# A change to a kernel

A Trainium2 kernel in raw Bass. Each change is traced through the code before it is run; then its result is given, and at the end why.

## The inputs

The reference program's inputs, by name, type and shape:

~~~text
x: float32 [8, 128, 128]
cond_8: float32 [8, 8]
L0_cond_W_base: float32 [128, 128]
L0_cond_b_base: float32 [128]
L0_cond_As: float32 [8, 16, 128]
L0_cond_Bs: float32 [8, 128, 16]
L0_ffn_router_w: float32 [8, 128]
L0_ffn_w1: float32 [8, 512, 128]
L0_ffn_b1: float32 [8, 512]
L0_ffn_w2: float32 [8, 128, 512]
L0_ffn_b2: float32 [8, 128]
L1_cond_W_up: float32 [8, 256, 128]
L1_cond_b_up: float32 [8, 256]
L1_cond_W_gate: float32 [8, 256, 128]
L1_cond_b_gate: float32 [8, 256]
L1_cond_W_down: float32 [8, 128, 256]
L1_cond_b_down: float32 [8, 128]
L1_ffn_Wg: float32 [128, 8]
L1_ffn_W1: float32 [8, 128, 512]
L1_ffn_b1: float32 [8, 512]
L1_ffn_W2: float32 [8, 512, 128]
L1_ffn_b2: float32 [8, 128]
~~~

## The kernel

This version passes the check below.

~~~python
from contextlib import ExitStack
import numpy as np
import concourse.bass as bass
from concourse import mybir
P = 128
T, C = 1024, 128
NC = T // P
E = 8
R = 16
F = 512
NF = F // P
FW = F + NF
H = 256
K = 2
LORA_SCALE = 32.0 / R
RING = 4
NB = K * T // P + E - 1
MIN_GROUPS = K * T // P // RING
MAX_GROUPS = -(-NB // RING)
NBP = MAX_GROUPS * RING
CAP = 256
NH = CAP // P
PAD = 4096
ROW = C + E
NJ = 8
STEPS = 9
NEG = -3.0e38
F32 = mybir.dt.float32
BF16 = mybir.dt.bfloat16
I32 = mybir.dt.int32
I16 = mybir.dt.int16
U32 = mybir.dt.uint32
ALU = mybir.AluOpType
ACT = mybir.ActivationFunctionType
AX = mybir.AxisListType
_WIDTHS = [("ident", P), ("tri", P), ("iota", P), ("rev", E), ("pcol", 1), ("blk0", E), ("lt", E * E),
           ("dval", K * NC), ("cval", NC), ("digits", STEPS * NJ)]
_AT, _n = {}, 0
for _name, _w in _WIDTHS:
    _AT[_name] = (_n, _n + _w)
    _n += _w
CONSTS = _n
BO, RT, CR, WB, LA, BB = 0, P, P + E, P + 2 * E, 2 * P + 2 * E, 3 * P + 2 * E
FIRST = BB + 1
B2R, C2R, CNR = 0, E * C, 2 * E * C
ROWS = CNR + NC * E
WU, WG, WD, BU, BG, BD = 0, H, 2 * H, 3 * H, 3 * H + 2, 3 * H + 4
CW = 3 * H + 5
def constants():
    t = np.zeros((P, CONSTS), np.float32)
    p = np.arange(P)
    def put(name, v):
        a, b = _AT[name]
        t[:, a:b] = v
    put("ident", np.eye(P))
    put("tri", p[:, None] < p[None, :])
    put("iota", p[None, :])
    put("rev", E - np.arange(E)[None, :])
    put("pcol", p[:, None])
    put("blk0", P * np.arange(E)[None, :])
    e = np.arange(E)
    put("lt", (e[None, :] < e[:, None]).reshape(1, -1))
    k, c = np.meshgrid(np.arange(K), np.arange(NC), indexing="ij")
    put("dval", (P * c + T * k - PAD).reshape(1, -1))
    put("cval", P * np.arange(NC)[None, :])
    put("digits", (np.arange(NJ)[None, :] * 0.5 / NJ ** np.arange(STEPS)[:, None]).reshape(1, -1))
    return t
def adaln_moe(nc, xT, x, first, second, rows, w1, w2, cond_w, gate_w, v1, c1, v2, consts, out):
    with ExitStack() as ctx:
        def sb(name, shape, dt=F32):
            return ctx.enter_context(nc.sbuf_tensor(name, shape, dt))
        def sem(name):
            return ctx.enter_context(nc.semaphore(name))
        rows0 = nc.dram_tensor("rows0", (T, C), F32).ap()
        rows1 = nc.dram_tensor("rows1", (T, ROW), F32).ap()
        picked = nc.dram_tensor("picked", (K * T, C), F32).ap()
        bank = [ctx.enter_context(nc.psum_tensor(f"bank{i}", [P, 512], F32)) for i in range(8)]
        xT_sb = sb("xT_sb", [P, T])
        x_sb = sb("x_sb", [P, NC, C])
        first_sb = sb("first_sb", [P, FIRST])
        bT_sb = first_sb[:, BO:BO + E * R]
        rt_sb = first_sb[:, RT:RT + E]
        cr_sb = first_sb[:, CR:CR + NC]
        wb_sb = first_sb[:, WB:WB + C]
        a_sb = first_sb[:, LA:LA + C]
        bb_sb = first_sb[:, BB:BB + 1]
        b_sb = sb("b_sb", [P, C])
        w1_sb = sb("w1_sb", [P, E * FW])
        w2_sb = sb("w2_sb", [P, E * NF * C])
        b2_sb = sb("b2_sb", [P, E * C])
        cw_sb = sb("cw_sb", [P, NC, CW])
        gw_sb = sb("gw_sb", [P, E])
        v1_sb = sb("v1_sb", [P, E, F])
        c1_sb = sb("c1_sb", [P, E * NF])
        v2_sb = sb("v2_sb", [P, E, NF, C])
        c2b_sb = sb("c2b_sb", [P, E, C])
        cst = sb("cst", [P, CONSTS])
        rows_in = v2_sb[0:1].rearrange("p e f c -> p (e f c)")[:, 0:ROWS]
        b2_row = rows_in[:, B2R:B2R + E * C]
        c2b_row = rows_in[:, C2R:C2R + E * C]
        crow = rows_in[:, CNR:CNR + NC * E].rearrange("p (b e) -> p b e", e=E)
        def const(name):
            a, b = _AT[name]
            return cst[:, a:b]
        tri = sb("tri", [P, P], BF16)
        iota = sb("iota", [P, P], BF16)
        ones = sb("ones", [P, P], BF16)
        cr2 = sb("cr2", [P, NC])
        m1s = sb("m1s", [P, NC, E])
        gmat = sb("gmat", [P, 2, NC, E])
        bsc = sb("bsc", [P, T])
        w_eff = sb("w_eff", [P, T])
        c_tok = sb("c_tok", [P, NC, C])
        lg = sb("lg", [P, NC, E])
        lg2 = sb("lg2", [P, NC, E])
        eq = sb("eq", [P, NC, E])
        top = sb("top", [P, K, NC])
        mr = sb("mr", [P, NC])
        sel = sb("sel", [P, K, NC, E])
        mask = sb("mask", [P, NC, E], BF16)
        nbig = sb("nbig", [P, E, E])
        nblk = sb("nblk", [P, E])
        before = sb("before", [P, E, E])
        cblk = sb("cblk", [P, E])
        cinc = sb("cinc", [P, E])
        base = sb("base", [P, E])
        pos = sb("pos", [P, NC, E])
        psel = sb("psel", [P, K, NC, E])
        posk = sb("posk", [P, K * NC], I16)
        blk = sb("blk", [P, K * NC], I16)
        loc = sb("loc", [P, K * NC], I16)
        slot1h = sb("slot1h", [P, P, K * NC], BF16)
        blk1h = sb("blk1h", [P, K * NC, NBP], BF16)
        blkv = sb("blkv", [P, K * NC, 2, NBP], BF16)
        idxf = sb("idxf", [P, NBP])
        sidx = sb("sidx", [P, NBP], I32)
        gidx = sb("gidx", [P, NBP], I32)
        bexp = sb("bexp", [1, NBP, E])
        bexf = sb("bexf", [1, NBP])
        bexi = sb("bexi", [1, NBP], I32)
        nall = sb("nall", [1, 1], I32)
        more = sb("more", [1, 1], I32)
        shifted = sb("shifted", [P, NC, E])
        expd = sb("expd", [P, NC, E])
        zsum = sb("zsum", [P, NC])
        dif2 = sb("dif2", [P, NC])
        scrap = sb("scrap", [P, 1])
        wt = sb("wt", [P, K, NC])
        den = sb("den", [P, NC])
        den2 = sb("den2", [P, NC])
        xs = sb("xs", [P, RING, C])
        xsT = sb("xsT", [P, 2, P])
        w1_now = sb("w1_now", [P, 2, FW])
        hT = sb("hT", [P, 2, F])
        y0 = sb("y0", [P, NBP, C])
        got = sb("got", [P, K, NC, C])
        xa = bsc[:].rearrange("p (c d) -> p c d", c=NC)
        cols0 = y0[:, 0:NC].rearrange("p c d -> p (c d)").bitcast(BF16).rearrange("p (s i) -> p s i", i=K * NC)
        cols1 = xT_sb[:].bitcast(BF16).rearrange("p (s i) -> p s i", i=K * NC)
        x1 = c_tok
        carg = sb("carg", [1, NC, E])
        cmax = sb("cmax", [1, NC])
        cexp = sb("cexp", [1, NC], I32)
        x1T = sb("x1T", [P, 2, P])
        su = sb("su", [P, 2, 2, P])
        hid = sb("hid", [P, 2, 2, P])
        dT = w_eff
        row = sb("row", [P, NC, ROW])
        th = sb("th", [P, NC, E])
        sc = sb("sc", [P, NC, E])
        tau = sb("tau", [P, E])
        thr = sb("thr", [P, NJ, E])
        cmp_ = sb("cmp", [P, NC, NJ * E], BF16)
        reach = sb("reach", [P, NJ, E])
        gteq = sb("gteq", [P, 2, NC * E], BF16)
        pe_ = sb("pe_", [P, NC, E])
        pg_ = sb("pg_", [P, NC, E])
        past = sb("past", [P, NC, E])
        posi = sb("posi", [P, NC * E], I16)
        half = sb("half", [P, NC * E], I16)
        loc1 = sb("loc1", [P, E, NC], I16)
        one1 = slot1h[:].rearrange("p s i -> p (s i)").rearrange("p (r s c) -> p r s c", r=2, c=NC)
        hlf1h = sb("hlf1h", [P, NC * E, NH], BF16)
        hlfv = sb("hlfv", [P, NC, E, 2, NH], BF16)
        idx1 = sb("idx1", [P, E * NH], I32)
        xg = sb("xg", [P, E * NH, ROW])
        xgT = sb("xgT", [P, 2, CAP])
        h1T = sb("h1T", [P, 2, NF, CAP])
        yb = sb("yb", [P, 2, NH, C])
        y1 = sb("y1", [P, 2, NH, C])
        in_first, in_xT, in_const, in_second, in_w1, in_w2, in_x, in_cw = (sem(n) for n in (
            "in_first", "in_xT", "in_const", "in_second", "in_w1", "in_w2", "in_x", "in_cw"))
        in_gw, in_v, in_rows, spread = sem("in_gw"), sem("in_v"), sem("in_rows"), sem("spread")
        dve = sem("dve_steps")
        consts_ready = sem("consts_ready")
        cexp_ready = sem("cexp_ready")
        cr2_ready, m1_ready, m1s_ready, g_ready, gmat_ready, logits = (sem(n) for n in (
            "cr2_ready", "m1_ready", "m1s_ready", "g_ready", "gmat_ready", "logits"))
        bsc_ready, w_summed, w_eff_ready, cols_ready = (sem(n) for n in (
            "bsc_ready", "w_summed", "w_eff_ready", "cols_ready"))
        projected, c_tok_ready, rows0_written = sem("projected"), sem("c_tok_ready"), sem("rows0_written")
        mask_ready, prefix, onehots, slots = (sem(n) for n in ("mask_ready", "prefix", "onehots", "slots"))
        idx_ready, bexp_ready, shift_ready, exp_ready = (sem(n) for n in (
            "idx_ready", "bexp_ready", "shift_ready", "exp_ready"))
        gathered = [sem(f"gathered_{q}") for q in range(RING)]
        x_turned, xsT_ready, w1_now_ready, h_ready, hT_ready, y_ready, y_kept, scattered, xa_ready = (
            sem(n) for n in ("x_turned", "xsT_ready", "w1_now_ready", "h_ready", "hT_ready",
                             "y_ready", "y_kept", "scattered", "xa_ready"))
        PIECES = [(0, 1), (1, 4), (4, NC)]
        got_in = [sem(f"got_in_{h}") for h in range(len(PIECES))]
        x1_ready, x1_turned, x1T_ready, upgate, silu_ready, hid_ready, down, dT_ready = (sem(n) for n in (
            "x1_ready", "x1_turned", "x1T_ready", "upgate", "silu_ready", "hid_ready", "down", "dT_ready"))
        d_turned, row_ready, logits1, tanh_ready, sc_ready, rows1_written, out_init = (sem(n) for n in (
            "d_turned", "row_ready", "logits1", "tanh_ready", "sc_ready", "rows1_written", "out_init"))
        cmp_ready, counted, gteq_ready, prefix1, onehot1, slots1, idx1_ready = (sem(n) for n in (
            "cmp_ready", "counted", "gteq_ready", "prefix1", "onehot1", "slots1", "idx1_ready"))
        gathered1 = [sem(f"gathered1_{e}") for e in range(E)]
        added = [sem(f"added_{e}") for e in range(E)]
        xg_turned, xgT_ready, h1_ready, h1T_ready, y1_ready, y1_kept, y1_sent = (sem(n) for n in (
            "xg_turned", "xgT_ready", "h1_ready", "h1T_ready", "y1_ready", "y1_kept", "y1_sent"))
        AHEAD = 4
        GATHERS_AHEAD = 6
        def run_blocks(eng, groups, stages):
            def step(k, q, first, last=0):
                for i, work in stages:
                    if first >= i >= last:
                        work(k - i, (q - i) % RING, first - i)
            for k in range(RING):
                step(k, k, k)
            with eng.Fori(1, groups) as g:
                for q in range(RING):
                    step(RING * g + q, q, NBP)
            for j in range(max(i for i, _ in stages)):
                step(groups * RING + j, j, NBP, last=j + 1)
        block = ctx.enter_context(nc.Block())
        @block.sync
        def _(sp):
            def load(dst, src, s):
                sp.dma_start(dst, src).then_inc(s, 16)
            load(first_sb[:], first, in_first)
            load(xT_sb[:], xT, in_xT)
            load(cst[:], consts, in_const)
            load(b_sb[:], second, in_second)
            load(rows_in, rows, in_rows)
            load(w1_sb[:], w1, in_w1)
            W2H = E * NF * C // 2
            load(w2_sb[:, 0:W2H], w2[:, 0:W2H], in_w2)
            for g in range(2):
                sp.wait_ge(c_tok_ready, g + 1)
                load(rows0.rearrange("(c p) d -> p c d", p=P)[:, 4 * g:4 * g + 4], c_tok[:, 4 * g:4 * g + 4],
                     rows0_written)
            load(w2_sb[:, W2H:], w2[:, W2H:], in_w2)
            def load_cond(b):
                e = sp.value_load(cexp[0:1, b:b + 1], min_val=0, max_val=E - 1)
                load(cw_sb[:, b], cond_w[bass.ds(e, 1)].rearrange("o p w -> (o p) w"), in_cw)
            load(gw_sb[:], gate_w, in_gw)
            load(c1_sb[:], c1, in_gw)
            sp.wait_ge(cexp_ready, 1)
            sp.wait_ge(spread, 2)
            for e in range(E):
                sp.wait_ge(x_turned, 2 * e + 1)
                load_cond(e)
                sp.wait_ge(x_turned, 2 * e + 2)
                load(v1_sb[:, e], v1[:, e * F:(e + 1) * F], in_v)
                load(v2_sb[:, e].rearrange("p f c -> p (f c)"), v2[:, e * NF * C:(e + 1) * NF * C], in_v)
            load(x_sb[:], x.rearrange("(c p) d -> p c d", p=P), in_x)
            groups = sp.value_load(more[0:1, 0:1], min_val=0, max_val=MAX_GROUPS - MIN_GROUPS) + MIN_GROUPS
            sp.wait_ge(scattered, groups * (16 * RING))
            for h, (c0, c1_) in enumerate(PIECES):
                for k in range(K):
                    load(got[:, k, c0:c1_], picked.rearrange("(k c p) d -> k p c d", p=P, k=K)[k, :, c0:c1_], got_in[h])
            sp.wait_ge(x1_ready, NC)
            load(out.rearrange("(c p) d -> p c d", p=P), x1[:], out_init)
            sp.wait_ge(row_ready, NC)
            sp.wait_ge(sc_ready, 1)
            load(rows1.rearrange("(c p) d -> p c d", p=P), row[:], rows1_written)
        @block.gpsimd
        def _(pool):
            pool.wait_ge(in_rows, 16)
            pool.partition_broadcast(b2_sb[:], b2_row).then_inc(spread, 1)
            pool.partition_broadcast(c2b_sb[:].rearrange("p e c -> p (e c)"), c2b_row).then_inc(spread, 1)
            pool.wait_ge(idx_ready, 1)
            pool.wait_ge(rows0_written, 32)
            groups = pool.value_load(more[0:1, 0:1], min_val=0, max_val=MAX_GROUPS - MIN_GROUPS) + MIN_GROUPS
            def rows_at(idx, i):
                return bass.IndirectOffsetOnAxis(ap=idx[:, i:i + 1].bitcast(U32), axis=0)
            def gather(b):
                if b >= RING:
                    pool.wait_ge(x_turned, b - RING + 1)
                pool.indirect_dma_start(out=xs[:, b % RING], out_offset=None, in_=rows0,
                                        in_offset=rows_at(gidx, b)).then_inc(gathered[b % RING], 16)
            def scatter(b):
                pool.wait_ge(y_kept, b + 1)
                pool.indirect_dma_start(out=picked, out_offset=rows_at(sidx, b), in_=y0[:, b], in_offset=None,
                                        bounds_check=K * T - 1, oob_is_err=False).then_inc(scattered, 16)
            LAG = 6
            def move_group(g):
                for b in range(RING * g, RING * g + RING):
                    gather(b)
                    if b >= LAG:
                        scatter(b - LAG)
            def move_rest(g):
                def last():
                    for b in range(RING * g - LAG, RING * g):
                        scatter(b)
                if g == MAX_GROUPS:
                    last()
                    return
                with pool.If(groups > g):
                    move_group(g)
                    move_rest(g + 1)
                with pool.Else():
                    last()
            for g in range(MIN_GROUPS):
                move_group(g)
            move_rest(MIN_GROUPS)
            def gather1(e):
                pool.wait_ge(idx1_ready, e + 1)
                for h in range(NH):
                    i = e * NH + h
                    pool.indirect_dma_start(out=xg[:, i], out_offset=None, in_=rows1,
                                            in_offset=rows_at(idx1, i)).then_inc(gathered1[e], 16)
            def add(e):
                pool.wait_ge(y1_kept, e + 1)
                if e:
                    pool.wait_ge(added[e - 1], 16 * NH)
                for h in range(NH):
                    i = e * NH + h
                    pool.indirect_dma_start(out=out, out_offset=rows_at(idx1, i), in_=y1[:, e % 2, h],
                                            in_offset=None, compute_op=ALU.add).then_inc(added[e], 16)
            pool.wait_ge(rows1_written, 16)
            for e in range(GATHERS_AHEAD):
                gather1(e)
            pool.wait_ge(out_init, 16)
            for e in range(E):
                add(e)
                if e + GATHERS_AHEAD < E:
                    gather1(e + GATHERS_AHEAD)
            pool.wait_ge(added[E - 1], 16 * NH)
        @block.tensor
        def _(pe):
            ident = const("ident")
            def keep_warm(out_bank, n):
                for _ in range(n):
                    pe.matmul(out_bank[:], ones[:], ones[:].unsqueeze(1).to_broadcast([P, 4, P]), start=True, stop=True)
            pe.wait_ge(consts_ready, 1)
            keep_warm(bank[7], 6)
            pe.wait_ge(in_first, 16)
            pe.matmul(bank[0][:, 0:E], bT_sb, rt_sb, start=True, stop=True).then_inc(m1_ready, 1)
            keep_warm(bank[7], 1)
            rt_all = rt_sb.unsqueeze(1).to_broadcast([P, NC, E])
            pe.matmul(bank[1][:, 0:NC * E], wb_sb, rt_all, start=True, stop=False)
            pe.wait_ge(m1s_ready, 1)
            pe.matmul(bank[1][:, 0:NC * E], a_sb, m1s[:].rearrange("p b e -> p (b e)"), start=False, stop=True)
            pe.matmul(bank[1][:, NC * E:2 * NC * E], bb_sb.to_broadcast([P, P]), rt_all, start=True, stop=True).then_inc(g_ready, 1)
            keep_warm(bank[7], 1)
            pe.wait_ge(in_const, 16)
            four_idents = ident.unsqueeze(1).to_broadcast([P, 4, P])
            pe.matmul(bank[2][:], wb_sb, four_idents, start=True, stop=False)
            pe.wait_ge(in_xT, 16)
            pe.wait_ge(gmat_ready, 1)
            for c in range(NC):
                mm = pe.matmul(bank[4][:, E * c:E * c + E], xT_sb[:, P * c:P * c + P], gmat[:, 0, c], start=True, stop=True)
            mm.then_inc(logits, 1)
            pe.matmul(bank[3][:], wb_sb, four_idents, start=True, stop=False)
            def sum_weights(g):
                pe.wait_ge(bsc_ready, 4 * g + 4)
                pe.matmul(bank[2 + g][:], a_sb, bsc[:, 512 * g:512 * g + 512], start=False, stop=True).then_inc(w_summed, 1)
            def project(g):
                pe.wait_ge(w_eff_ready, g + 1)
                for c in range(4 * g, 4 * g + 4):
                    mm = pe.matmul(bank[5 + g][:, P * (c % 4):P * (c % 4) + P], xT_sb[:, P * c:P * c + P],
                                   w_eff[:, P * c:P * c + P], start=True, stop=True)
                mm.then_inc(projected, 1)
            def running_counts(out_ap, m, width):
                pe.matmul(out_ap[:, 0:width], tri[:], m[:, 0:width], start=True, stop=True)
                for d in range(1, NC):
                    pe.matmul(out_ap[:, d * width:NC * width], ones[:], m[:, 0:(NC - d) * width],
                              start=(d == 1), stop=False)
                pe.matmul(out_ap[:, width:NC * width], tri[:], m[:, width:NC * width], start=False, stop=True)
            def totals(out_ap, m, width):
                for c in range(NC):
                    mm = pe.matmul(out_ap, ones[:], m[:, c * width:(c + 1) * width], start=(c == 0), stop=(c == NC - 1))
                return mm
            sum_weights(0)
            sum_weights(1)
            pe.wait_ge(mask_ready, 1)
            m0 = mask[:].rearrange("p c e -> p (c e)")
            running_counts(bank[7][:, 0:NC * E], m0, E)
            totals(bank[0][:, 0:E], m0, E).then_inc(prefix, 1)
            project(0)
            project(1)
            keep_warm(bank[3], 8)
            pe.wait_ge(onehots, 1)
            for i in range(K * NC):
                mm = pe.matmul(bank[1][:, 0:2 * NBP], slot1h[:, :, i], blkv[:, i].rearrange("p v b -> p (v b)"),
                               start=(i == 0), stop=(i == K * NC - 1))
            mm.then_inc(slots, 1)
            keep_warm(bank[0], 12)
            pe.wait_ge(bexp_ready, 1)
            groups = pe.value_load(more[0:1, 0:1], min_val=0, max_val=MAX_GROUPS - MIN_GROUPS) + MIN_GROUPS
            pe.wait_ge(in_w2, 32)
            def turn_x(k, q, n):
                pe.wait_ge(gathered[q], (k - q) * (16 // RING) + 16)
                if n >= 2:
                    pe.wait_ge(xsT_ready, k - 1)
                pe.transpose(bank[q % 2][:, 0:P], xs[:, q], ident).then_inc(x_turned, 1)
            def up(k, q, n):
                pe.wait_ge(w1_now_ready, k + 1)
                pe.wait_ge(xsT_ready, k + 1)
                if n >= 2:
                    pe.wait_ge(hT_ready, k - 1)
                for f in range(NF):
                    mm = pe.matmul(bank[2 + q % 2][:, P * f:P * f + P], w1_now[:, q % 2, P * f:P * f + P], xsT[:, q % 2],
                                   start=True, stop=True)
                mm.then_inc(h_ready, 1)
            def down0(k, q, n):
                e = pe.value_load(bexi[0:1, bass.ds(k, 1)], min_val=0, max_val=E - 1)
                pe.wait_ge(hT_ready, k + 1)
                if n >= 2:
                    pe.wait_ge(y_kept, k - 1)
                for f in range(NF):
                    mm = pe.matmul(bank[6 + q % 2][:, 0:C], hT[:, q % 2, P * f:P * f + P],
                                   w2_sb[:, bass.ds(e * (NF * C) + f * C, C)], start=(f == 0), stop=(f == NF - 1))
                mm.then_inc(y_ready, 1)
            run_blocks(pe, groups, [(0, turn_x), (1, up), (2, down0)])
            pe.wait_ge(scattered, groups * (16 * RING))
            keep_warm(bank[0], 12)
            pe.wait_ge(in_cw, 16 * NC)
            def turn_x1(b):
                pe.wait_ge(x1_ready, b + 1)
                if b >= 2:
                    pe.wait_ge(x1T_ready, b - 1)
                pe.transpose(bank[b % 2][:, 0:P], x1[:, b], ident).then_inc(x1_turned, 1)
            def up_gate(b):
                pe.wait_ge(x1T_ready, b + 1)
                if b >= 2:
                    pe.wait_ge(hid_ready, b - 1)
                for m in range(4):
                    mm = pe.matmul(bank[2 + b % 2][:, P * m:P * m + P], cw_sb[:, b, P * m:P * m + P], x1T[:, b % 2],
                                   start=True, stop=True)
                mm.then_inc(upgate, 1)
            def down1(b):
                pe.wait_ge(hid_ready, b + 1)
                if b >= 2:
                    pe.wait_ge(dT_ready, b - 1)
                for h in range(2):
                    mm = pe.matmul(bank[4 + b % 2][:, 0:P], cw_sb[:, b, WD + P * h:WD + P * h + P],
                                   hid[:, b % 2, h], start=(h == 0), stop=(h == 1))
                mm.then_inc(down, 1)
            def turn_d(b):
                pe.wait_ge(dT_ready, b + 1)
                if b >= 1:
                    pe.wait_ge(row_ready, b)
                pe.transpose(bank[6][:, 0:P], dT[:, P * b:P * b + P], ident).then_inc(d_turned, 1)
                mm = pe.matmul(bank[7][:, E * b:E * b + E], dT[:, P * b:P * b + P], gw_sb[:], start=True, stop=True)
                return mm
            pe.wait_ge(in_gw, 32)
            for b in range(NC + 3):
                if b < NC:
                    turn_x1(b)
                if 0 <= b - 1 < NC:
                    up_gate(b - 1)
                if 0 <= b - 2 < NC:
                    down1(b - 2)
                if 0 <= b - 3 < NC:
                    mm = turn_d(b - 3)
            mm.then_inc(logits1, 1)
            for s in range(STEPS):
                pe.wait_ge(cmp_ready, s + 1)
                for c in range(NC):
                    mm = pe.matmul(bank[0][:, 0:E * NJ], ones[:], cmp_[:, c], start=(c == 0), stop=(c == NC - 1))
                mm.then_inc(counted, 1)
            pe.wait_ge(gteq_ready, 1)
            running_counts(bank[2][:, 0:NC * E], gteq[:, 0], E)
            for d in range(NC):
                pe.matmul(bank[3][:, 0:NC * E], ones[:], gteq[:, 0, d * E:(d + 1) * E].unsqueeze(1).to_broadcast([P, NC, E]),
                          start=(d == 0), stop=False)
            for d in range(1, NC):
                pe.matmul(bank[3][:, d * E:NC * E], ones[:], gteq[:, 1, 0:(NC - d) * E], start=False, stop=False)
            pe.matmul(bank[3][:, 0:NC * E], tri[:], gteq[:, 1], start=False, stop=True).then_inc(prefix1, 1)
            def find_slots(e):
                pe.wait_ge(onehot1, e + 1)
                if e:
                    pe.wait_ge(idx1_ready, e)
                for c in range(NC):
                    mm = pe.matmul(bank[1][:, 0:2 * NH], one1[:, e % 2, :, c],
                                   hlfv[:, c, e].rearrange("p v h -> p (v h)"), start=(c == 0), stop=(c == NC - 1))
                mm.then_inc(slots1, 1)
            def turn_xg(e):
                pe.wait_ge(gathered1[e], 16 * NH)
                if e >= 1:
                    pe.wait_ge(xgT_ready, e)
                for h in range(NH):
                    mm = pe.transpose(bank[0][:, P * h:P * h + P], xg[:, e * NH + h, 0:C], ident)
                mm.then_inc(xg_turned, 1)
            def up1(e, h):
                pe.wait_ge(xgT_ready, e + 1)
                g = 2 * (e % 2) + h
                if e >= 2:
                    pe.wait_ge(h1T_ready, 4 * (e - 2) + 2 * h + 2)
                for f in range(2):
                    fc = 2 * h + f
                    mm = pe.matmul(bank[2 + g][:, CAP * f:CAP * f + CAP], v1_sb[:, e, P * fc:P * fc + P],
                                   xgT[:, e % 2], start=True, stop=True)
                mm.then_inc(h1_ready, 1)
            def down_e(e):
                pe.wait_ge(h1T_ready, 4 * (e + 1))
                if e >= 2:
                    pe.wait_ge(y1_ready, e - 1)
                for h in range(NH):
                    for f in range(NF):
                        mm = pe.matmul(bank[6 + e % 2][:, C * h:C * h + C], h1T[:, e % 2, f, P * h:P * h + P],
                                       v2_sb[:, e, f], start=(f == 0), stop=(f == NF - 1))
                mm.then_inc(y1_sent, 1)
            pe.wait_ge(in_v, 16 * 2 * E)
            keep_warm(bank[7], 6)
            for e in range(AHEAD):
                find_slots(e)
                keep_warm(bank[7], 2)
            turn_xg(0)
            for e in range(E + 1):
                for h in range(2):
                    if e < E:
                        up1(e, h)
                    if AHEAD + 2 * e + h < E:
                        find_slots(AHEAD + 2 * e + h)
                if e + 1 < E:
                    turn_xg(e + 1)
                if e >= 1:
                    down_e(e - 1)
        @block.scalar
        def _(act):
            act.wait_ge(in_second, 16)
            act.wait_ge(cr2_ready, 1)
            for c in range(NC):
                act.activation(bsc[:, C * c:C * c + C], b_sb[:], ACT.Identity, scale=cr2[:, c:c + 1]).then_inc(bsc_ready, 1)
            act.wait_ge(in_const, 16)
            act.activation(cols0, const("iota").unsqueeze(2).to_broadcast([P, P, K * NC]), ACT.Copy).then_inc(cols_ready, 1)
            for g in range(2):
                act.wait_ge(w_summed, g + 1)
                act.activation(w_eff[:, 512 * g:512 * g + 512], bank[2 + g][:], ACT.Copy).then_inc(w_eff_ready, 1)
            for g in range(2):
                act.wait_ge(projected, g + 1)
                act.activation(c_tok[:, 4 * g:4 * g + 4].rearrange("p c d -> p (c d)"), bank[5 + g][:], ACT.Copy).then_inc(c_tok_ready, 1)
            act.activation(cols1, const("iota").unsqueeze(2).to_broadcast([P, P, K * NC]), ACT.Copy).then_inc(cols_ready, 1)
            act.wait_ge(shift_ready, 1)
            act.activation(expd[:], shifted[:], ACT.Exp).then_inc(exp_ready, 1)
            act.activation(den[:], dif2[:], ACT.Exp).then_inc(exp_ready, 1)
            act.activation(scrap[:], bb_sb, ACT.Silu)
            def take_x(k, q, n):
                act.wait_ge(x_turned, k + 1)
                if n >= 2:
                    act.wait_ge(h_ready, k - 1)
                act.activation(xsT[:, q % 2], bank[q % 2][:, 0:P], ACT.Identity, bias=bb_sb).then_inc(xsT_ready, 1)
            def take_h(k, q, n):
                act.wait_ge(h_ready, k + 1)
                if n >= 2:
                    act.wait_ge(y_ready, k - 1)
                for f in range(NF):
                    ins = act.activation(hT[:, q % 2, P * f:P * f + P], bank[2 + q % 2][:, P * f:P * f + P], ACT.Relu,
                                         bias=w1_now[:, q % 2, F + f:F + f + 1])
                ins.then_inc(hT_ready, 1)
            act.wait_ge(bexp_ready, 1)
            groups = act.value_load(more[0:1, 0:1], min_val=0, max_val=MAX_GROUPS - MIN_GROUPS) + MIN_GROUPS
            run_blocks(act, groups, [(0, take_x), (1, take_h)])
            def take_x1(b):
                act.wait_ge(x1_turned, b + 1)
                if b >= 2:
                    act.wait_ge(upgate, b - 1)
                act.activation(x1T[:, b % 2], bank[b % 2][:, 0:P], ACT.Copy).then_inc(x1T_ready, 1)
            def silu(b):
                act.wait_ge(upgate, b + 1)
                if b >= 2:
                    act.wait_ge(hid_ready, b - 1)
                for h in range(2):
                    ins = act.activation(su[:, b % 2, h], bank[2 + b % 2][:, P * h:P * h + P], ACT.Silu,
                                         bias=cw_sb[:, b, BU + h:BU + h + 1])
                ins.then_inc(silu_ready, 1)
            def take_d(b):
                act.wait_ge(down, b + 1)
                act.activation(dT[:, P * b:P * b + P], bank[4 + b % 2][:, 0:P], ACT.Identity,
                               bias=cw_sb[:, b, BD:BD + 1]).then_inc(dT_ready, 1)
            def take_row(b):
                act.wait_ge(d_turned, b + 1)
                act.activation(row[:, b, 0:C], bank[6][:, 0:P], ACT.Copy).then_inc(row_ready, 1)
            for b in range(NC + 3):
                if b < NC:
                    take_x1(b)
                if 0 <= b - 1 < NC:
                    silu(b - 1)
                if 0 <= b - 2 < NC:
                    take_d(b - 2)
                if 0 <= b - 3 < NC:
                    take_row(b - 3)
            act.wait_ge(logits1, 1)
            act.activation(th[:].rearrange("p c e -> p (c e)"), bank[7][:, 0:NC * E], ACT.Tanh, scale=0.5).then_inc(tanh_ready, 1)
            act.activation(scrap[:], bb_sb, ACT.Gelu)
            def take_xg(e):
                act.wait_ge(xg_turned, e + 1)
                if e >= 2:
                    act.wait_ge(h1_ready, 2 * (e - 1))
                act.activation(xgT[:, e % 2], bank[0][:, 0:CAP], ACT.Copy).then_inc(xgT_ready, 1)
            def gelu(e):
                if e >= 2:
                    act.wait_ge(y1_sent, e - 1)
                for f in range(NF):
                    if f % 2 == 0:
                        act.wait_ge(h1_ready, 2 * e + f // 2 + 1)
                    act.activation(h1T[:, e % 2, f], bank[2 + 2 * (e % 2) + f // 2][:, CAP * (f % 2):CAP * (f % 2) + CAP],
                                   ACT.Gelu, bias=c1_sb[:, e * NF + f:e * NF + f + 1]).then_inc(h1T_ready, 1)
            take_xg(0)
            for e in range(E):
                gelu(e)
                if e + 1 < E:
                    take_xg(e + 1)
        @block.vector
        def _(v):
            done = [0]
            def link(ins):
                done[0] = done[0] + 1
                ins.then_inc(dve, 1)
                v.wait_ge(dve, done[0])
            def bc(ap, dim, n):
                return ap.unsqueeze(dim).to_broadcast([*ap.shape[:dim], n, *ap.shape[dim:]])
            def int_sum(out_ap, in_ap):
                with nc.allow_low_precision(reason="integers, exact in float32"):
                    return v.tensor_reduce(out_ap, in_ap, AX.X, ALU.add)
            v.memset(ones[:], 1.0).then_inc(consts_ready, 1)
            v.wait_ge(in_first, 16)
            v.tensor_scalar(cr2[:], cr_sb, LORA_SCALE, None, ALU.mult).then_inc(cr2_ready, 1)
            v.wait_ge(cr2_ready, 1)
            v.wait_ge(m1_ready, 1)
            v.tensor_tensor(m1s[:], bc(bank[0][:, 0:E], 1, NC), bc(cr2[:], 2, E), ALU.mult).then_inc(m1s_ready, 1)
            v.wait_ge(g_ready, 1)
            v.tensor_copy(gmat[:].rearrange("p v b e -> p (v b e)"), bank[1][:, 0:2 * NC * E]).then_inc(gmat_ready, 1)
            v.wait_ge(in_const, 16)
            v.tensor_copy(tri[:], const("tri"))
            v.tensor_copy(iota[:], const("iota"))
            v.wait_ge(gmat_ready, 1)
            v.wait_ge(logits, 1)
            link(v.tensor_tensor(lg[:].rearrange("p c e -> p (c e)"), bank[4][:, 0:NC * E],
                                 gmat[:, 1].rearrange("p c e -> p (c e)"), ALU.add))
            for k in range(K):
                src = (lg, lg2)[k]
                link(v.tensor_reduce(top[:, k], src[:], AX.X, ALU.max))
                link(v.tensor_tensor(eq[:], src[:], bc(top[:, k], 2, E), ALU.is_equal))
                link(v.tensor_tensor(eq[:], eq[:], bc(const("rev"), 1, NC), ALU.mult))
                link(v.tensor_reduce(mr[:], eq[:], AX.X, ALU.max))
                link(v.tensor_tensor(sel[:, k], eq[:], bc(mr[:], 2, E), ALU.is_equal))
                if k == 0:
                    link(v.scalar_tensor_tensor(lg2[:], sel[:, 0], NEG, lg[:], ALU.mult, ALU.add))
            v.tensor_tensor(mask[:], sel[:, 0], sel[:, 1], ALU.add).then_inc(mask_ready, 1)
            v.tensor_tensor(dif2[:], top[:, 1], top[:, 0], ALU.subtract)
            v.tensor_tensor(shifted[:], lg[:], bc(top[:, 0], 2, E), ALU.subtract).then_inc(shift_ready, 1)
            v.wait_ge(prefix, 1)
            link(v.tensor_tensor(nbig[:], bc(bank[0][:, 0:E], 2, E), bc(const("blk0"), 1, E), ALU.is_gt))
            link(v.tensor_reduce(nblk[:], nbig[:], AX.X, ALU.add))
            link(v.tensor_tensor(before[:], bc(nblk[:], 1, E), const("lt").rearrange("p (a b) -> p a b", b=E), ALU.mult))
            link(v.tensor_reduce(cblk[:], before[:], AX.X, ALU.add))
            link(v.tensor_scalar(base[:], cblk[:], float(P), None, ALU.mult))
            link(v.tensor_tensor(pos[:], bank[7][:, 0:NC * E].rearrange("p (c e) -> p c e", e=E), bc(base[:], 1, NC), ALU.add))
            for k in range(K):
                v.tensor_tensor(psel[:, k], sel[:, k], pos[:], ALU.mult)
            link(v.tensor_tensor(cinc[:], cblk[:], nblk[:], ALU.add))
            int_sum(posk[:], psel[:].rearrange("p k c e -> p (k c) e"))
            link(v.tensor_tensor(bexp[:], bc(cinc[0:1], 1, NBP), bc(iota[0:1, 0:NBP], 2, E), ALU.is_le))
            v.tensor_scalar(blk[:], posk[:], 7, None, ALU.logical_shift_right)
            v.tensor_scalar(loc[:], posk[:], P - 1, None, ALU.bitwise_and)
            link(v.tensor_reduce(bexf[:], bexp[:], AX.X, ALU.add))
            v.tensor_tensor(blk1h[:], bc(iota[:, 0:NBP], 1, K * NC), bc(blk[:], 2, NBP), ALU.is_equal)
            link(v.tensor_scalar(nall[:], cinc[0:1, E - 1:E], float(RING - 1 - RING * MIN_GROUPS), None, ALU.add))
            v.tensor_scalar(blkv[:, :, 0], blk1h[:], const("pcol"), None, ALU.mult)
            v.tensor_tensor(blkv[:, :, 1], blk1h[:], bc(const("dval"), 2, NBP), ALU.mult)
            v.wait_ge(cols_ready, 1)
            v.tensor_tensor(slot1h[:], cols0, bc(loc[:], 1, P), ALU.is_equal).then_inc(onehots, 1)
            v.tensor_scalar(more[:], nall[:], 2, None, ALU.logical_shift_right)
            v.tensor_scalar(bexi[:], bexf[:], float(E - 1), None, ALU.min).then_inc(bexp_ready, 1)
            v.wait_ge(slots, 1)
            link(v.tensor_reduce(idxf[:], bank[1][:, 0:2 * NBP].rearrange("p (v b) -> p b v", v=2), AX.X, ALU.add))
            link(v.tensor_scalar(sidx[:], idxf[:], float(PAD), None, ALU.add))
            v.tensor_scalar(gidx[:], sidx[:], T - 1, None, ALU.bitwise_and).then_inc(idx_ready, 1)
            v.wait_ge(in_rows, 16)
            link(v.tensor_reduce(cmax[:], crow, AX.X, ALU.max))
            link(v.tensor_tensor(carg[:], crow, bc(cmax[:], 2, E), ALU.is_equal))
            link(v.tensor_tensor(carg[:], carg[:], bc(const("rev")[0:1], 1, NC), ALU.mult))
            link(v.tensor_reduce(cmax[:], carg[:], AX.X, ALU.max))
            v.tensor_scalar(cexp[:], cmax[:], -1.0, float(E), ALU.mult, ALU.add).then_inc(cexp_ready, 1)
            v.wait_ge(spread, 2)
            v.wait_ge(in_w1, 16)
            def take_w1(k, q, n):
                e = v.value_load(bexi[0:1, bass.ds(k, 1)], min_val=0, max_val=E - 1)
                if n >= 2:
                    v.wait_ge(hT_ready, k - 1)
                v.tensor_copy(w1_now[:, q % 2], w1_sb[:, bass.ds(e * FW, FW)]).then_inc(w1_now_ready, 1)
            def add_b2(k, q, n):
                e = v.value_load(bexi[0:1, bass.ds(k, 1)], min_val=0, max_val=E - 1)
                v.wait_ge(y_ready, k + 1)
                v.tensor_tensor(y0[:, bass.ds(k, 1)].rearrange("p o c -> p (o c)"), bank[6 + q % 2][:, 0:C],
                                b2_sb[:, bass.ds(e * C, C)], ALU.add).then_inc(y_kept, 1)
            v.wait_ge(bexp_ready, 1)
            groups = v.value_load(more[0:1, 0:1], min_val=0, max_val=MAX_GROUPS - MIN_GROUPS) + MIN_GROUPS
            run_blocks(v, groups, [(0, take_w1), (2, add_b2)])
            v.wait_ge(exp_ready, 2)
            link(v.tensor_reduce(zsum[:], expd[:], AX.X, ALU.add))
            link(v.scalar_tensor_tensor(den2[:], zsum[:], 1e-9, den[:], ALU.mult, ALU.add))
            link(v.tensor_scalar(den2[:], den2[:], 1.0, None, ALU.add))
            link(v.reciprocal(wt[:, 0], den2[:]))
            link(v.tensor_tensor(wt[:, 1], wt[:, 0], den[:], ALU.mult))
            v.wait_ge(in_x, 16)
            def add_first(c):
                for h, (c0, c1_) in enumerate(PIECES):
                    if c == c0:
                        v.wait_ge(got_in[h], 32)
                v.scalar_tensor_tensor(xa[:, c], got[:, 0, c], wt[:, 0, c:c + 1], x_sb[:, c], ALU.mult, ALU.add).then_inc(xa_ready, 1)
            def add_second(c):
                v.wait_ge(xa_ready, c + 1)
                v.scalar_tensor_tensor(x1[:, c], got[:, 1, c], wt[:, 1, c:c + 1], xa[:, c], ALU.mult, ALU.add).then_inc(x1_ready, 1)
            def gate_up(b):
                v.wait_ge(silu_ready, b + 1)
                if b >= 2:
                    v.wait_ge(down, b - 1)
                for h in range(2):
                    ins = v.scalar_tensor_tensor(hid[:, b % 2, h], bank[2 + b % 2][:, P * (2 + h):P * (3 + h)],
                                                 cw_sb[:, b, BG + h:BG + h + 1], su[:, b % 2, h], ALU.add, ALU.mult)
                ins.then_inc(hid_ready, 1)
            v.wait_ge(in_cw, 16 * NC)
            add_first(0)
            add_second(0)
            add_first(1)
            add_second(1)
            add_first(2)
            add_second(2)
            for b in range(NC):
                for c in {0: (3,), 1: (4, 5), 2: (6, 7)}.get(b, ()):
                    add_first(c)
                    add_second(c)
                gate_up(b)
            v.wait_ge(cols_ready, 2)
            v.wait_ge(tanh_ready, 1)
            link(v.tensor_scalar(sc[:], th[:], 1.0, 0.5, ALU.add, ALU.mult))
            v.tensor_copy(row[:, :, C:ROW], sc[:]).then_inc(sc_ready, 1)
            link(v.memset(tau[:], 0.0))
            for s in range(STEPS):
                digit = const("digits")[:, NJ * s:NJ * s + NJ]
                link(v.tensor_tensor(thr[:], bc(tau[:], 1, NJ), bc(digit, 2, E), ALU.add))
                v.tensor_tensor(cmp_[:].rearrange("p c (j e) -> p c j e", j=NJ), bc(sc[:], 2, NJ),
                                bc(thr[:], 1, NC), ALU.is_ge).then_inc(cmp_ready, 1)
                v.wait_ge(counted, s + 1)
                link(v.scalar_tensor_tensor(reach[:], bank[0][:, 0:E * NJ].rearrange("p (j e) -> p j e", j=NJ), float(CAP),
                                            thr[:], ALU.is_ge, ALU.mult))
                link(v.tensor_reduce(tau[:], reach[:].rearrange("p j e -> p e j"), AX.X, ALU.max))
            gt = gteq[:, 0].rearrange("p (c e) -> p c e", e=E)
            at = gteq[:, 1].rearrange("p (c e) -> p c e", e=E)
            v.tensor_tensor(gt, sc[:], bc(tau[:], 1, NC), ALU.is_gt)
            ins = v.tensor_tensor(at, sc[:], bc(tau[:], 1, NC), ALU.is_equal)
            ins.then_inc(gteq_ready, 1)
            v.wait_ge(gteq_ready, 1)
            link(v.tensor_tensor(pg_[:], gt, at, ALU.add))
            link(v.tensor_scalar(past[:], pg_[:], -float(T), float(T), ALU.mult, ALU.add))
            v.wait_ge(prefix1, 1)
            link(v.tensor_tensor(pg_[:], bank[2][:, 0:NC * E].rearrange("p (c e) -> p c e", e=E), gt, ALU.mult))
            v.tensor_tensor(pg_[:], pg_[:], past[:], ALU.add)
            link(v.tensor_tensor(pe_[:], bank[3][:, 0:NC * E].rearrange("p (c e) -> p c e", e=E), at, ALU.mult))
            link(v.tensor_tensor(posi[:].rearrange("p (c e) -> p c e", e=E), pg_[:], pe_[:], ALU.add))
            v.tensor_scalar(half[:], posi[:], 7, None, ALU.logical_shift_right)
            link(v.tensor_scalar(loc1[:].rearrange("p e c -> p c e"), posi[:].rearrange("p (c e) -> p c e", e=E), P - 1, None,
                                 ALU.bitwise_and))
            link(v.tensor_tensor(hlf1h[:], bc(iota[:, 0:NH], 1, NC * E), bc(half[:], 2, NH), ALU.is_equal))
            v.tensor_scalar(hlfv[:, :, :, 0].rearrange("p c e h -> p (c e) h"), hlf1h[:], const("pcol"), None, ALU.mult)
            v.tensor_tensor(hlfv[:, :, :, 1].rearrange("p c e h -> p c e h"), hlf1h[:].rearrange("p (c e) h -> p c e h", e=E),
                            bc(bc(const("cval"), 2, E), 3, NH), ALU.mult)
            def place(e):
                if e >= 2:
                    v.wait_ge(slots1, e - 1)
                v.tensor_tensor(one1[:, e % 2], cols1[:, :, 0:NC], bc(loc1[:, e], 1, P),
                                ALU.is_equal).then_inc(onehot1, 1)
            def index(e):
                v.wait_ge(slots1, e + 1)
                int_sum(idx1[:, NH * e:NH * e + NH],
                        bank[1][:, 0:2 * NH].rearrange("p (v h) -> p h v", v=2)).then_inc(idx1_ready, 1)
            def score(e):
                v.wait_ge(y1_sent, e + 1)
                if e >= 2:
                    v.wait_ge(added[e - 2], 16 * NH)
                v.tensor_tensor(yb[:, e % 2], bank[6 + e % 2][:, 0:NH * C].rearrange("p (h c) -> p h c", c=C),
                                bc(c2b_sb[:, e], 1, NH), ALU.add).then_inc(y1_ready, 1)
                v.wait_ge(y1_ready, e + 1)
                for h in range(NH):
                    ins = v.tensor_scalar(y1[:, e % 2, h], yb[:, e % 2, h], xg[:, e * NH + h, C + e:C + e + 1], None, ALU.mult)
                ins.then_inc(y1_kept, 1)
            for e in range(E):
                place(e)
                index(e)
            for e in range(E):
                score(e)
def kernel(x, cond_8, L0_cond_W_base, L0_cond_b_base, L0_cond_As, L0_cond_Bs, L0_ffn_router_w, L0_ffn_w1,
           L0_ffn_b1, L0_ffn_w2, L0_ffn_b2, L1_cond_W_up, L1_cond_b_up, L1_cond_W_gate, L1_cond_b_gate,
           L1_cond_W_down, L1_cond_b_down, L1_ffn_Wg, L1_ffn_W1, L1_ffn_b1, L1_ffn_W2, L1_ffn_b2):
    import concourse.bacc as _bacc
    from concourse.bass_utils import run_bass_kernel_spmd as _run
    a = np.asarray
    table = constants()
    xf = a(x).reshape(T, C)
    parts = (P, E, F // P, C)
    cond_w = np.concatenate([
        a(L1_cond_W_up).transpose(0, 2, 1), a(L1_cond_W_gate).transpose(0, 2, 1),
        a(L1_cond_W_down).transpose(0, 2, 1).reshape(E, 2, P, C).transpose(0, 2, 1, 3).reshape(E, P, 2 * C),
        a(L1_cond_b_up).reshape(E, 2, P).transpose(0, 2, 1), a(L1_cond_b_gate).reshape(E, 2, P).transpose(0, 2, 1),
        a(L1_cond_b_down).reshape(E, P, 1)], axis=2)
    laid_out = {
        "xT": xf.T,
        "x": xf,
        "first": np.concatenate([
            a(L0_cond_Bs).transpose(1, 0, 2).reshape(C, E * R), a(L0_ffn_router_w).T,
            np.repeat(a(cond_8).T, R, axis=0), a(L0_cond_W_base), a(L0_cond_As).reshape(E * R, C),
            a(L0_cond_b_base).reshape(C, 1)], axis=1),
        "second": a(L0_cond_Bs).transpose(0, 2, 1).reshape(E * R, C),
        "w1": np.concatenate([a(L0_ffn_w1).transpose(2, 0, 1), a(L0_ffn_b1).reshape(E, NF, P).transpose(2, 0, 1)],
                             axis=2).reshape(P, E * FW),
        "rows": np.concatenate([a(L0_ffn_b2).reshape(1, E * C), a(L1_ffn_b2).reshape(1, E * C),
                                a(cond_8).reshape(1, NC * E)], axis=1),
        "w2": a(L0_ffn_w2).transpose(2, 0, 1).reshape(NF, P, E, C).transpose(1, 2, 0, 3).reshape(P, E * NF * C),
        "cond_w": cond_w,
        "gate_w": a(L1_ffn_Wg),
        "v1": a(L1_ffn_W1).transpose(1, 0, 2).reshape(C, E * F),
        "c1": a(L1_ffn_b1).reshape(E, NF, P).transpose(2, 0, 1).reshape(P, E * NF),
        "v2": a(L1_ffn_W2).reshape(E, NF, P, C).transpose(2, 0, 1, 3).reshape(P, E * NF * C),
        "consts": table,
    }
    nc = _bacc.Bacc("TRN2", target_bir_lowering=False, num_devices=1)
    arrays, args = {}, []
    for name in ("xT", "x", "first", "second", "rows", "w1", "w2", "cond_w", "gate_w", "v1", "c1", "v2", "consts"):
        v = laid_out[name]
        v = np.ascontiguousarray(v)
        arrays[f"in_{name}"] = v
        args.append(nc.dram_tensor(f"in_{name}", v.shape, mybir.dt.from_np(v.dtype), kind="ExternalInput").ap())
    args.append(nc.dram_tensor("out_x", (T, C), F32, kind="ExternalOutput").ap())
    adaln_moe(nc, *args)
    r = _run(nc, [arrays], core_ids=[0])
    return r.results[0]["out_x"].reshape(NC, P, C)
~~~

## The check

Each version is built for the chip and then run in the instruction-level simulator with its race detector on. The run must end, and the outputs must be finite and agree with the reference within bounds. A version can fail by a data race, a semaphore race, a deadlock, NaN or inf, wrong values, a read of memory that it has not written, or a refusal by the build. The simulator fills memory that was never written with NaN and refuses most reads of bytes that still belong to an earlier tile. The race detector takes semaphore waits and drains, with what follows from them, as order. Queue order serves between TensorE's matmuls and transposes, except in the row-tile case below; on another engine it does not order a compute instruction's write after an earlier compute instruction's read, whatever the distance. It also counts as data races, when nothing orders them, two engines on one PSUM bank and 32-partition quadrant, reads included; two matmuls from different row tiles of one tiling mode into one bank and quadrant; and two Pool instructions in which different Q7 cores both read or both write the same 16 partitions, the cores being counted from each operand's start partition. A wait on an engine's compute instruction covers its earlier compute instructions. Most reads of SBUF or PSUM bytes last written under another tensor's name are refused, padding included.

## Change 1, to the kernel above

~~~diff
--- before.py
+++ after.py
@@ -321,10 +321,10 @@
                     pool.indirect_dma_start(out=xg[:, i], out_offset=None, in_=rows1,
                                             in_offset=rows_at(idx1, i)).then_inc(gathered1[e], 16)
             def add(e):
-                pool.wait_ge(y1_kept, e + 1)
                 if e:
                     pool.wait_ge(added[e - 1], 16 * NH)
                 for h in range(NH):
+                    pool.wait_ge(y1_kept, NH * e + h + 1)
                     i = e * NH + h
                     pool.indirect_dma_start(out=out, out_offset=rows_at(idx1, i), in_=y1[:, e % 2, h],
                                             in_offset=None, compute_op=ALU.add).then_inc(added[e], 16)
@@ -506,13 +506,13 @@
                 mm.then_inc(h1_ready, 1)
             def down_e(e):
                 pe.wait_ge(h1T_ready, 4 * (e + 1))
-                if e >= 2:
-                    pe.wait_ge(y1_ready, e - 1)
                 for h in range(NH):
+                    if e >= 1:
+                        pe.wait_ge(y1_ready, NH * (e - 1) + h + 1)
                     for f in range(NF):
-                        mm = pe.matmul(bank[6 + e % 2][:, C * h:C * h + C], h1T[:, e % 2, f, P * h:P * h + P],
+                        mm = pe.matmul(bank[6 + h][:, 0:C], h1T[:, e % 2, f, P * h:P * h + P],
                                        v2_sb[:, e, f], start=(f == 0), stop=(f == NF - 1))
-                mm.then_inc(y1_sent, 1)
+                    mm.then_inc(y1_sent, 1)
             pe.wait_ge(in_v, 16 * 2 * E)
             keep_warm(bank[7], 6)
             for e in range(AHEAD):
@@ -520,15 +520,18 @@
                 keep_warm(bank[7], 2)
             turn_xg(0)
             for e in range(E + 1):
-                for h in range(2):
-                    if e < E:
-                        up1(e, h)
-                    if AHEAD + 2 * e + h < E:
-                        find_slots(AHEAD + 2 * e + h)
+                if e < E:
+                    up1(e, 0)
+                    if AHEAD + 2 * e < E:
+                        find_slots(AHEAD + 2 * e)
+                if e >= 1:
+                    down_e(e - 1)
                 if e + 1 < E:
                     turn_xg(e + 1)
-                if e >= 1:
-                    down_e(e - 1)
+                if e < E:
+                    up1(e, 1)
+                    if AHEAD + 2 * e + 1 < E:
+                        find_slots(AHEAD + 2 * e + 1)
         @block.scalar
         def _(act):
             act.wait_ge(in_second, 16)
@@ -601,19 +604,20 @@
                 if e >= 2:
                     act.wait_ge(h1_ready, 2 * (e - 1))
                 act.activation(xgT[:, e % 2], bank[0][:, 0:CAP], ACT.Copy).then_inc(xgT_ready, 1)
-            def gelu(e):
+            def gelu(e, h):
                 if e >= 2:
-                    act.wait_ge(y1_sent, e - 1)
-                for f in range(NF):
-                    if f % 2 == 0:
-                        act.wait_ge(h1_ready, 2 * e + f // 2 + 1)
-                    act.activation(h1T[:, e % 2, f], bank[2 + 2 * (e % 2) + f // 2][:, CAP * (f % 2):CAP * (f % 2) + CAP],
-                                   ACT.Gelu, bias=c1_sb[:, e * NF + f:e * NF + f + 1]).then_inc(h1T_ready, 1)
+                    act.wait_ge(y1_sent, NH * (e - 1))
+                act.wait_ge(h1_ready, 2 * e + h + 1)
+                for f in range(2):
+                    fc = 2 * h + f
+                    act.activation(h1T[:, e % 2, fc], bank[2 + 2 * (e % 2) + h][:, CAP * f:CAP * f + CAP],
+                                   ACT.Gelu, bias=c1_sb[:, e * NF + fc:e * NF + fc + 1]).then_inc(h1T_ready, 1)
             take_xg(0)
             for e in range(E):
-                gelu(e)
+                gelu(e, 0)
                 if e + 1 < E:
                     take_xg(e + 1)
+                gelu(e, 1)
         @block.vector
         def _(v):
             done = [0]
@@ -779,21 +783,20 @@
                 v.wait_ge(slots1, e + 1)
                 int_sum(idx1[:, NH * e:NH * e + NH],
                         bank[1][:, 0:2 * NH].rearrange("p (v h) -> p h v", v=2)).then_inc(idx1_ready, 1)
-            def score(e):
-                v.wait_ge(y1_sent, e + 1)
+            def score(e, h):
+                v.wait_ge(y1_sent, NH * e + h + 1)
                 if e >= 2:
                     v.wait_ge(added[e - 2], 16 * NH)
-                v.tensor_tensor(yb[:, e % 2], bank[6 + e % 2][:, 0:NH * C].rearrange("p (h c) -> p h c", c=C),
-                                bc(c2b_sb[:, e], 1, NH), ALU.add).then_inc(y1_ready, 1)
-                v.wait_ge(y1_ready, e + 1)
-                for h in range(NH):
-                    ins = v.tensor_scalar(y1[:, e % 2, h], yb[:, e % 2, h], xg[:, e * NH + h, C + e:C + e + 1], None, ALU.mult)
-                ins.then_inc(y1_kept, 1)
+                v.tensor_tensor(yb[:, e % 2, h], bank[6 + h][:, 0:C], c2b_sb[:, e], ALU.add).then_inc(y1_ready, 1)
+                v.wait_ge(y1_ready, NH * e + h + 1)
+                v.tensor_scalar(y1[:, e % 2, h], yb[:, e % 2, h], xg[:, e * NH + h, C + e:C + e + 1], None,
+                                ALU.mult).then_inc(y1_kept, 1)
             for e in range(E):
                 place(e)
                 index(e)
             for e in range(E):
-                score(e)
+                for h in range(NH):
+                    score(e, h)
 def kernel(x, cond_8, L0_cond_W_base, L0_cond_b_base, L0_cond_As, L0_cond_Bs, L0_ffn_router_w, L0_ffn_w1,
            L0_ffn_b1, L0_ffn_w2, L0_ffn_b2, L1_cond_W_up, L1_cond_b_up, L1_cond_W_gate, L1_cond_b_gate,
            L1_cond_W_down, L1_cond_b_down, L1_ffn_Wg, L1_ffn_W1, L1_ffn_b1, L1_ffn_W2, L1_ffn_b2):
~~~

### Trace

1. The diff, in order.
 - `add`: the single wait `y1_kept >= e + 1` becomes `y1_kept >= NH * e + h + 1` inside the h loop. Touches `y1`, `out`, `added[e]`.
 - `down_e`: output moves from `bank[6 + e % 2]`, columns `C*h`, to `bank[6 + h][:, 0:C]`. The `y1_ready` wait is per half from e = 1, and `y1_sent` is incremented per half.
 - PE main loop: now `up1(e,0)`, slots, `down_e(e-1)`, `turn_xg(e+1)`, `up1(e,1)`, slots.
 - `gelu` is split by h, with `y1_sent >= NH * (e - 1)`. ACT order is now `gelu(e,0)`, `take_xg(e+1)`, `gelu(e,1)`.
 - `score` is split by h. Touches `yb`, `y1`, `y1_ready`, `y1_kept`.

2. Counts of `y1_sent`. PE raises it once per half: down(0,0)=1, down(0,1)=2, down(3,0)=7, down(7,1)=16. `score(e, h)` waits for `NH * e + h + 1`: 1, 2, 7 and 16 for those halves. `gelu(2,*)` waits for 2, the last half of `down_e(0)`, which was the last reader of `h1T[:, 0]`. `gelu(7,*)` waits for 12, which is down(5,1), the last reader of slot 1. The old constants are scaled at both readers, so nothing is left in the old units.

3. Counts of `y1_ready`. Vector raises it on the `tensor_tensor` that reads the bank: score(0,0)=1, score(0,1)=2, score(6,1)=14. `down_e(1)` waits for 1 before bank 6 and 2 before bank 7. `down_e(4)` waits for 7 and 8, which are score(3,0) and score(3,1). `down_e(7)` waits for 13 and 14. Each wait names exactly the last reader of the bank about to be written.

4. Can PE and Vector meet in one bank and quadrant? The Trainium skill's PSUM page says that any such overlap of two engines collides, even on disjoint columns. While Vector reads bank 6 for (e,0), PE may write bank 7 for (e,1), which is another bank. The next write to bank 6 is (e+1,0), held by `y1_ready >= 2e + 1`. Reads of bank 7 follow `y1_sent >= 2e + 2`. No pair is left open.

5. First use of bank 7 by `down_e(0)`, which formerly used only bank 6. Earlier PE writers of bank 7 are `keep_warm`, on the same queue. The last other reader is ACT's Tanh. Vector waits for `tanh_ready`, then raises `cmp_ready`, which PE waits for. Bank 6's last reader, `take_row(7)`, precedes Tanh on ACT and is covered by the same chain. Each half is one accumulation group with `start=(f == 0)` alone in its bank, so no group clears another's bits.

6. Banks 2 to 5. `gelu(e,h)` reads `bank[2 + 2 * (e % 2) + h]`, both column halves, after `h1_ready >= 2e + h + 1`. `up1` still raises `h1_ready` in the order (0,0), (0,1), (1,0), so (1,0) is 3 on both sides. Rewrites: `up1(2,0)` waits `h1T_ready >= 2`, the two increments of `gelu(0,0)`; `up1(2,1)` waits for 4. `up1(7,1)` waits for 24, and `gelu(5,1)` ends at 4*5 + 4 = 24. `down_e(e)` waits for 4(e+1), all four chunks.

7. Bank 0 and `xgT`. `turn_xg(e+1)` now falls between `up1(e,0)` and `up1(e,1)`. Might `take_xg` overwrite an `xgT` slot that `up1(e,1)` still needs? `take_xg(1)` writes slot 1 while `up1(0,1)` reads slot 0. `take_xg(2)` writes slot 0 after `h1_ready >= 2`, which is `up1(0,1)`. `take_xg(7)` waits for 12, which is `up1(5,1)`, the last reader of slot 1. Bank 0 is rewritten by `turn_xg(e)` after `xgT_ready >= e`, meaning `take_xg(e-1)` has read it.

8. Deadlock between PE and ACT, run by hand.
 - e = 0: `up1(0,0)` needs `xgT_ready` 1; `turn_xg(1)` needs the same; `up1(0,1)` needs nothing more. ACT does `gelu(0,0)`, `take_xg(1)`, `gelu(0,1)`.
 - e = 1: `up1(1,0)` needs `xgT_ready` 2, given by `take_xg(1)`. `down_e(0)` needs `h1T_ready` 4, given by `gelu(0,1)`, whose `h1_ready` 2 came from e = 0. Then `turn_xg(2)` and `up1(1,1)`.
 - ACT next runs `gelu(1,0)`, `take_xg(2)` (`xg_turned` 3), `gelu(1,1)` (`h1_ready` 4).
 - Middle, e = 4: `down_e(3)` needs `h1T_ready` 16 from `gelu(3,1)`, which follows `take_xg(4)`; `turn_xg(4)` and `up1(3,1)` were issued at e = 3.
 - e = 7 has no `turn_xg(8)` and ACT skips `take_xg(8)`. e = 8 performs only `down_e(7)`, with `h1T_ready` 32.
 No ring forms.

9. Deadlock with Vector and Pool. Vector runs all of `place`/`index` before any `score`. `index(7)` needs `find_slots(7)`, issued at the end of e = 1. The earlier `down_e(0)` waits for no `y1_ready`; the first that does, `down_e(1)`, is at e = 2, after `find_slots(7)`. Slot calls remain 4, 5, 6, 7 in order. `turn_xg(6)` at e = 5 needs `gather1(6)`, behind `add(0)`, which needs `y1_kept` 2 from `down_e(0)`. `turn_xg(7)` at e = 6 needs `add(1)`, hence `y1_kept` 4 and `down_e(1)`. `down_e(7)` needs score(6,*), which needs `added[4]`, which needs `y1_kept` 10 from `down_e(4)`. All point backwards.

10. `yb` on Vector. Does score(2,0) write `yb[:, 0, 0]` while score(0,0)'s `tensor_scalar` may still read it? Before it, Vector waited `y1_ready >= 4` on score(1,1)'s `tensor_tensor`; a wait on a compute instruction covers its engine's earlier compute instructions, including that read. The read after write in each half is held by `y1_ready >= NH * e + h + 1`: 1 at (0,0), 16 at (7,1).

11. `y1` and the scatter. `y1_kept` reaches 2e + h + 1 at score(e,h)'s `tensor_scalar`, and `add` waits for just that. While DMA h = 0 reads `y1[:, e % 2, 0]`, Vector writes half 1, disjoint bytes. Reuse at e + 2 waits for `added[e] >= 32`, both DMAs. The Trainium skill's DMA page warns that accumulates into the same bytes must be separated: experts stay separated by `added[e - 1]` at 32, and the two halves of one expert hold different slots, hence different rows, with `out_init` awaited before. Only the full 32 of each `added` is awaited, so partial sums decide nothing.

12. New operands: `yb[:, e % 2, h]`, `bank[6 + h][:, 0:C]` and `c2b_sb[:, e]` are all [128, 128] fp32, with one PSUM input on Vector. The `xg` score column is reached through `gathered1[e]`, `turn_xg(e)` and `y1_sent`. `c2b_sb` is behind `spread` 2. The arithmetic is unchanged.

13. Forecast: no fault was met. The riskiest new access is PE's rewrite of `bank[6 + h]` one expert later instead of two, closed by `pe.wait_ge(y1_ready, NH * (e - 1) + h + 1)`. The version should pass.

Verdict before the run: it passes the check (chance of passing: 96 in 100).

### Result

The version passed the check.

## Why change 1 passed

A near version failed with a semaphore race:

~~~text
SemaphoreRace: DVE (I-2701) waits for semaphore $182 added_0 >= 16, which can be met by Pool (I-547) (incremented it to 16) and also by Pool (I-551) (incremented it to 32): on hardware the wait may pass after either.
~~~

From that version to this one:

~~~diff
--- before.py
+++ after.py
@@ -787,5 +787,5 @@
                 v.wait_ge(y1_sent, NH * e + h + 1)
                 if e >= 2:
-                    v.wait_ge(added[e - 2], 16 * (h + 1))
+                    v.wait_ge(added[e - 2], 16 * NH)
                 v.tensor_tensor(yb[:, e % 2, h], bank[6 + h][:, 0:C], c2b_sb[:, e], ALU.add).then_inc(y1_ready, 1)
                 v.wait_ge(y1_ready, NH * e + h + 1)
~~~

The easiest place to break is the reuse of `y1[:, e % 2]`, now handed over one half at a time to two scatters. `add(e)` issues two DMAs on one semaphore, each `.then_inc(added[e], 16)`, and no wait on the first stands between them: `pool.wait_ge(y1_kept, NH * e + h + 1)` orders only the issue of each. `score` keeps `v.wait_ge(added[e - 2], 16 * NH)`, that is 32, which needs both DMAs in full.

The near version had `16 * (h + 1)` there, so `score(2, 0)` waited for `added_0 >= 16`. The message says that I-547 and I-551 could each meet that wait; they are likely the two scatters of `add(0)`. The rule on ambiguous increments comes from the message. The Trainium skill's DMA page gives the chip's reason: each DMA raises the semaphore by parts from up to 16 engines that finish independently, so with two in flight, 16 does not show that the first has landed. In the near version `score(2, 0)` could then overwrite `y1[:, 0, 0]` while the scatter of half 0 still read it (not run on a chip).

The bank reuse holds by `pe.wait_ge(y1_ready, NH * (e - 1) + h + 1)`, which names the last reader of `bank[6 + h]`.

The trace in hindsight. The forecast was right. Step 11 decided it for the line at issue: reuse at e + 2 waits for 32, and no partial sum of `added` is awaited. Steps 3 and 4 closed the bank reuse; for `down_e(7)` the waits recount to 13 and 14, as stated.

Step 5 is false in "Earlier PE writers of bank 7 are `keep_warm`": `running_counts`, `down0` for odd blocks and the gate matmuls of `turn_d` write it too. All are on the TensorE queue, and the Tanh chain that the step names still covers the last reader, so its conclusion stands.

The pass settles, for the simulator, the doubts on deadlock in steps 8 and 9 and on `yb` in step 10. No step rested on left-out lines.

To carry over. When a buffer's handover is split into halves whose DMAs share one semaphore and may both be in flight, check that the reuse wait still asks for the full count of all of them, not for the share of one half.
